# A change to a kernel

A Trainium2 kernel in raw Bass. Each change is traced through the code before it is run; then its result is given, and at the end why.

## The inputs

From the reference program:

~~~python
kernel_name = 'mk_seq_preln_d1_jaxref_r4_c3c013'
~~~

The reference program's inputs, by name, type and shape:

~~~text
L0_attn_x: float32 [4, 2048, 512]
L0_attn_time_maa_k: float32 [1, 1, 512]
L0_attn_time_maa_v: float32 [1, 1, 512]
L0_attn_time_maa_r: float32 [1, 1, 512]
L0_attn_time_maa_g: float32 [1, 1, 512]
L0_attn_time_decay: float32 [32, 1]
L0_attn_time_faaaa: float32 [32, 1]
L0_attn_Wr: float32 [512, 512]
L0_attn_Wk: float32 [512, 512]
L0_attn_Wv: float32 [512, 512]
L0_attn_Wg: float32 [512, 512]
L0_attn_Wo: float32 [512, 512]
L0_attn_gamma: float32 [512]
L0_attn_beta: float32 [512]
L0_ffn_W0: float32 [2048, 512]
L0_ffn_bias0: float32 [2048]
L0_ffn_W1: float32 [512, 2048]
L0_ffn_bias1: float32 [512]
~~~

## The kernel

This version passes the check below. Parts that the changes do not touch are left out, as marked.

~~~python
from contextlib import ExitStack
import numpy as np
import concourse.bass as bass
from concourse import mybir
F32, F16, I32 = mybir.dt.float32, mybir.dt.float16, mybir.dt.int32
ALU = mybir.AluOpType
ACT = mybir.ActivationFunctionType
AX = mybir.AxisListType
P = 128
C = 512
H, N = 32, 16
G = C // P
HID = 2048
Q = 64
BT, NT = 256, 2
NCH = BT // Q
T = 2048
NH = HID // P
UNITS = 16
RING = 5
LN_EPS = 1e-5
GN_EPS = 1e-5 * 144
KS = 2.0 ** 10
ATT_S = 2.0 ** -5
STATE_S = 2.0 ** -7
YG_S = 2.0 ** -1
EXP_BITS = 0x7F800000
RSQRT_MAGIC = 0x5F3759DF
def due(count):
    return not isinstance(count, int) or count > 0
RSQRT_STEPS = 11
# ... lines 32 to 45 left out
PASSES = ((0, 0), (0, 1), (1, 0))
STACK_PER = 16 * 3
K_, R_, V_, G_, O_ = range(5)
ORDER = (K_, R_, V_, G_, O_)
PIECES = 8
PREPARED_AT = (("R1", "V0", "V1", "X1", "G0", "sc1", "G1", "sc2"),
               ("V0", "V1", "X1", "G0", "sc1", "G1", "sc2", "sc3"))
SQRT_BIAS = 0x1FC00000
POW2_PER = 7
def piece(n, place):
    return PIECES * n + PREPARED_AT[n].index(place) if n < 2 and place in PREPARED_AT[n] else None
def rows(t):
    return slice(P * t, P * t + P)
def by_head(ap):
    return ap.rearrange("p (h d) -> p h d", h=H)
def program(nc, ctx, a, consts, x, out, wd, nb):
    def sb(name, shape, dt=F32, own=ctx):
        return own.enter_context(nc.sbuf_tensor(name, shape, dt))
    def ps(name, shape, dt=F32):
        return ctx.enter_context(nc.psum_tensor(name, shape, dt))
    def sem(name):
        return ctx.enter_context(nc.semaphore(name))
# ... lines 68 to 71 left out
    def x_rows(x, n):
        return x[NT * n:NT * n + NT, :, :].rearrange("t p c -> p t c")
    ident = sb("ident", [P, P])
    WT = sb("WT", [P, 5, 2, G, C], F16)
# ... lines 76 to 106 left out
    B = ps("B", [P, C])
# ... lines 108 to 123 left out
    s_vh, s_vl, s_vw, s_vwh, s_vwl, s_kN, s_tg, s_gT = (
        sem(f"s_{v}") for v in ("vh", "vl", "vw", "vwh", "vwl", "kN", "tg", "gT"))
    s_sc, s_am, s_ah, s_al, s_av, s_in, s_kv, s_km, s_S, s_wsf, s_Sh, s_Sl, s_yi, s_y = (
        sem(f"s_{v}") for v in ("sc", "am", "ah", "al", "av", "in", "kv", "km", "S", "wsf", "Sh", "Sl", "yi", "y"))
    s_sq, s_gs, s_gn, s_yn, s_yT, s_af, s_yg, s_ygh, s_ygl, s_Wo, s_x1, s_zero = (
# ... lines 129 to 131 left out
    LN_STEPS = 2 * NT + 2 + RSQRT_STEPS
    LN_PER, GN_PER = 2 + RSQRT_STEPS, 1 + RSQRT_STEPS
# ... lines 134 to 154 left out
    def dve_dx(eng, n):
        eng.wait_ge(s_xT, NT * (n + 1))
        eng.wait_ge(s_carry, n + 1)
        eng.tensor_tensor(dx[:, :, :], xnT[:, :, 0:BT], xnT[:, :, 1:BT + 1], ALU.subtract).then_inc(s_dx, 1)
    def dve_mix(eng, n, m, g):
        if g == 0:
            if m == 0:
                eng.wait_ge(s_dx, n + 1)
            before = 4 * n + m - 1
            if due(before):
                eng.wait_ge(s_ml, before)
        last = eng.scalar_tensor_tensor(out=mixf[:, m % 2, g, :], in0=dx[:, g, :], scalar=maa[:, m, g:g + 1],
                                        in1=xnT[:, g, 1:BT + 1], op0=ALU.mult, op1=ALU.add)
        if g == G - 1:
            last.then_inc(s_mix, 1)
    def act_norm(eng, n):
        eng.wait_ge(s_ln, LN_PER * (n + 1))
        for t in range(NT):
            eng.activation(xa[:, t, :], xa[:, t, :], ACT.Identity, bias=ln_n[:, t:t + 1],
                           scale=ln_r[:, t:t + 1]).then_inc(s_xn, 1)
    def act_xT(eng, n):
        if due(n):
            eng.wait_ge(s_dx, n)
            eng.wait_ge(s_mix, 4 * n)
        eng.wait_ge(s_carry, n + 1)
        for t in range(NT):
            eng.wait_ge(s_X, NT * n + t + 1)
            src = T32 if t else B[:, :]
            eng.activation(xnT[:, :, 1 + P * t:1 + P * t + P], src.rearrange("p (g t) -> p g t", g=G),
                           ACT.Copy).then_inc(s_xT, 1)
    def act_mix_hi(eng, n, m):
        eng.wait_ge(s_mix, 4 * n + m + 1)
        if m >= 2:
            eng.wait_ge((s_pK, s_pR)[m - 2], 2 * n + 2)
        elif due(2 * n):
            eng.wait_ge((s_pV, s_pG)[m], 2 * n)
        eng.activation(mix[:, m % 2, 0, :, :], mixf[:, m % 2, :, :], ACT.Copy).then_inc(s_mh, 1)
    def mix_lo(eng, n, m):
        eng.wait_ge(s_mh, 4 * n + m + 1)
        eng.tensor_tensor(mix[:, m % 2, 1, :, :], mixf[:, m % 2, :, :], mix[:, m % 2, 0, :, :],
                          ALU.subtract).then_inc(s_ml, 1)
    def pe_X(eng, n, t):
        eng.wait_ge(s_xn, NT * n + t + 1)
        dst = T32 if t else B
        for g in range(G):
            tr = eng.transpose(dst[:, rows(g)], xa[:, t, rows(g)], ident[:, :])
        tr.then_inc(s_X, 1)
    def place_of(j):
        if j < RING:
            return ring[:, j, :, :].rearrange("p k e -> p (k e)")
        if j < RING + 2:
            return hT[:, 8 * (j - RING):8 * (j - RING) + 8, :].rearrange("p k t -> p (k t)")
        return x1[:, 1, :, :].rearrange("p t c -> p (t c)").bitcast(F16)
    def raw_piece(j):
        return place_of(j).bitcast(F32)
    def parts_of(j):
        return place_of(j).rearrange("p (k e) -> p k e", k=2)
    def sp_raw(eng, n, j):
        if n == 0:
            source = W0[2 * P * j:2 * P * (j + 1), :]
        else:
            eng.wait_ge(s_stash[j], 16)
            source = W1[:, 2 * P * j:2 * P * (j + 1)]
        source = source.rearrange("(b p) c -> p b c", p=P)
        eng.dma_start(raw_piece(j).rearrange("p (b c) -> p b c", b=2 if n == 0 else G), source).then_inc(s_raw[j], 16)
# ... lines 220 to 237 left out
    def prepare():
# ... lines 239 to 245 left out
        dist, after, same = (tabs[:, Q * k:Q * k + Q] for k in range(3))
# ... lines 247 to 255 left out
        tp = own.enter_context(nc.psum_tensor("tp", [P, 3, 2, C], F32))
        landed = [own.enter_context(nc.semaphore(f"landed{u}")) for u in range(5)]
        s_tab, s_sum, s_all, s_tr, s_hi, s_lo = (
            own.enter_context(nc.semaphore(f"s_{v}")) for v in ("tab", "sum", "all", "tr", "hi", "lo"))
        s_scl = [own.enter_context(nc.semaphore(f"s_scl{u}")) for u in range(5)]
        nq = NT * 8
        def full(u):
            return 16 * G if u in (K_, R_) else 16
        def load(eng, u):
            if u in (K_, R_):
                source = weights[u].rearrange("(b q e) c -> b e q c", b=G, q=4)
                for b in range(G):
                    eng.dma_start(raw[:, u, b, :], source[b]).then_inc(landed[u], 16)
            else:
                eng.dma_start(raw[:, u, :, :], weights[u].rearrange("(b p) c -> p b c", p=P)).then_inc(landed[u], 16)
        def act_square(eng, u):
            eng.wait_ge(landed[u], full(u))
            if due(ORDER.index(u)):
                eng.wait_ge(s_sum, ORDER.index(u))
            eng.activation(junk[:, :], raw[:, u, :, :].rearrange("p b c -> p (b c)"), ACT.Square,
                           accum_out=sums[:, u:u + 1]).then_inc(s_sum, 1)
        def pool_most(eng, u):
            eng.wait_ge(s_sum, ORDER.index(u) + 1)
            eng.partition_all_reduce(sums[:, u:u + 1], sums[:, u:u + 1], P,
                                     bass.bass_isa.ReduceOp.max).then_inc(s_all, 1)
        def dve_scale(eng, u):
            eng.wait_ge(s_all, ORDER.index(u) + 1)
            for k in range(POW2_PER - 1):
                dve_power(eng, k, s_scl[u], 0, sums[:, u:u + 1], rho[:, u:u + 1], scl[:, u:u + 1])
            eng.wait_ge(s_scl[u], POW2_PER - 1)
        def act_hi(eng, u):
            eng.wait_ge(s_scl[u], POW2_PER - 1)
            for half in range(2):
                at = 2 * ORDER.index(u) + half
                eng.wait_ge(s_tr, at + 1)
                eng.activation(WT[:, u, 0, 2 * half:2 * half + 2, :], tp[:, at % 3, :, :], ACT.Identity,
                               scale=scl[:, u:u + 1]).then_inc(s_hi, 1)
        def dve_lo(eng, u):
            for half in range(2):
                at = 2 * ORDER.index(u) + half
                two = slice(2 * half, 2 * half + 2)
                eng.wait_ge(s_hi, at + 1)
                eng.scalar_tensor_tensor(out=WT[:, u, 1, two, :], in0=tp[:, at % 3, :, :], scalar=scl[:, u:u + 1],
                                         in1=WT[:, u, 0, two, :], op0=ALU.mult, op1=ALU.subtract).then_inc(s_lo, 1)
        def act_exps(eng):
            eng.wait_ge(s_n, 8)
            for q in range(nq):
                eng.activation(wmask[:, q, :], dist, ACT.Exp, scale=ep[:, q:q + 1]).then_inc(s_x, 1)
            eng.activation(wb[:, :], wb[:, :], ACT.Exp).then_inc(s_x, 1)
            eng.activation(wk[:, :], wk[:, :], ACT.Exp).then_inc(s_x, 1)
            eng.activation(ws[:, :], ec[:, :], ACT.Exp, scale=-float(Q)).then_inc(s_x, 1)
# ... lines 307 to 392 left out
                                if u == V_:
                                    tr = eng.matmul(dst, src, centring[:, :], start=True, stop=True)
                                else:
                                    tr = eng.transpose(dst, src, ident[:, :])
                        tr.then_inc(s_tr, 1)
            @block.scalar
            def _(eng):
                eng.dma_start(en[:, :], decay.rearrange("h o -> (h o)").partition_broadcast(P)).then_inc(s_tab, 16)
                eng.dma_start(tabs[:, :], consts["tabs"]).then_inc(s_tab, 16)
                eng.dma_start(un[:, :], bonus.rearrange("h o -> (h o)").partition_broadcast(P)).then_inc(s_tab, 16)
                eng.wait_ge(s_tab, 48)
                eng.activation(en[:, :], en[:, :], ACT.Exp).then_inc(s_e0, 1)
                act_norm(eng, 0)
                act_xT(eng, 0)
                act_square(eng, K_)
                act_square(eng, R_)
                act_mix_hi(eng, 0, 0)
                act_hi(eng, K_)
                act_mix_hi(eng, 0, 1)
                act_square(eng, V_)
                act_hi(eng, R_)
                act_square(eng, G_)
                act_hi(eng, V_)
                act_square(eng, O_)
                act_hi(eng, G_)
                act_exps(eng)
                act_hi(eng, O_)
            @block.gpsimd
            def _(eng):
                pool_most(eng, K_)
                pool_most(eng, R_)
                mix_lo(eng, 0, 0)
                mix_lo(eng, 0, 1)
                for u in (V_, G_, O_):
                    pool_most(eng, u)
            @block.vector
            def _(eng):
                for k in range(LN_STEPS):
                    dve_ln(eng, 0, k)
                eng.memset(xnT[:, :, 0:1], 0.0).then_inc(s_carry, 1)
                dve_exponents(eng)
                eng.wait_ge(s_maa, 64)
                dve_dx(eng, 0)
                for m in range(2):
                    for g in range(G):
                        dve_mix(eng, 0, m, g)
                for u in ORDER:
                    dve_scale(eng, u)
                    dve_lo(eng, u)
                dve_tables(eng)
        own.close()
    prepare()
    kT = sb("kT", [P, 2, G, BT], F16)
    rT = sb("rT", [P, 2, G, BT], F16)
    kx = sb("kx", [P, 4, G, BT], F16)
    rx = sb("rx", [P, 4, G, BT], F16)
    vbd = sb("vbd", [P, NT, 2, 2, 2, C // 2], F16)
    kN = sb("kN", [P, 2, G, NT, P], F16)
    vN = sb("vN", [P, NT, 2, 2, C // 2], F16)
    vw32 = sb("vw32", [P, C])
    vw = sb("vw", [P, NT, 2, C], F16)
    gT = sb("gT", [P, G, BT])
    att32 = sb("att32", [P, 2, C])
    att = sb("att", [P, 2, 2, 2 * C], F16)
    kv = sb("kv", [P, C])
    S = sb("S", [P, C])
    Shl = sb("Shl", [P, 2, 2, C], F16)
    yi = sb("yi", [P, C])
    ysq = yi
    y = sb("y", [P, NT, C])
    gn_s, gn_a, gn_r, gn_t = (sb(f"gn_{c}", [P, NT, H]) for c in "sart")
    ygT = sb("ygT", [P, G, BT])
    yg = sb("yg", [P, 2, G, BT], F16)
    f_bn = sb("f_bn", [P, NT, 6])
    f_mv = sb("f_mv", [P, NT, 2])
    fl_a, fl_r, fl_t, fl_n = (sb(f"fl_{c}", [P, NT]) for c in "artn")
    xh = sb("xh", [P, NT, C], F16)
    xT = sb("xT", [P, NT, G, P], F16)
    e16 = sb("e16", [P, NT, C], F16)
    sc = ps("sc", [P, 2, C])
    Y = ps("Y", [P, 2, C])
    F = ps("F", [P, 2, C])
    def in_step(n):
        return n < nb, 1 <= n <= nb, 2 <= n <= nb + 1, n + 1 < nb, 3 <= n <= nb + 2
    def act_piece_square(eng, n, j):
        q = PIECES * n + j
        eng.wait_ge(s_raw[j], 16 * (n + 1))
        if due(q):
            eng.wait_ge(s_psq, q)
        eng.activation(xh[:, :, :].rearrange("p t c -> p (t c)"), raw_piece(j), ACT.Square,
                       accum_out=f_sum[:, q:q + 1]).then_inc(s_psq, 1)
    def pool_piece_most(eng, k):
        if k < 2:
            eng.wait_ge(s_psq, 4 * k + 4)
            most = f_sum[:, 4 * k:4 * k + 4]
        else:
            eng.wait_ge(s_pm, 1)
            most = f_most[:, :]
        eng.partition_all_reduce(most, most, P, bass.bass_isa.ReduceOp.max).then_inc(s_pall, 1)
    def dve_piece_most(eng):
        eng.wait_ge(s_psq, 2 * PIECES)
        eng.tensor_reduce(f_most[:, :], f_sum[:, PIECES:2 * PIECES], AX.X, ALU.max).then_inc(s_pm, 1)
    def dve_piece_scale(eng, k):
        eng.wait_ge(s_pall, k + 1)
        at = slice(4 * k, 4 * k + 4) if k < 2 else slice(PIECES, PIECES + 1)
        most = f_sum[:, at] if k < 2 else f_most[:, :]
        for i in range(POW2_PER):
            dve_power(eng, i, s_pscl, POW2_PER * k, most, f_rho[:, at], f_scl[:, at])
    def piece_scale(q):
        k = q // 4 if q < PIECES else 2
        at = q if q < PIECES else PIECES
        return f_scl[:, at:at + 1], POW2_PER * k + POW2_PER - 1
    def pe_prepare(eng, n, place):
        q = piece(n, place)
        if q is None:
            return
        j = q % PIECES
        eng.wait_ge(s_raw[j], 16 * (n + 1))
        if due(q):
            eng.wait_ge(s_plo, q)
        for i in range(2):
            for b in range(G):
                if n == 0:
                    src = raw_piece(j)[:, C * i + P * b:C * i + P * b + P]
                else:
                    src = raw_piece(j)[:, 2 * P * b + P * i:2 * P * b + P * i + P]
                tr = eng.transpose(F[:, i, rows(b)], src, ident[:, :])
        tr.then_inc(s_ptr, 1)
    def act_prepare(eng, n, place):
        q = piece(n, place)
        if q is None:
            return
        scale, made = piece_scale(q)
        eng.wait_ge(s_pscl, made)
        eng.wait_ge(s_ptr, q + 1)
        eng.wait_ge(s_psq, PIECES * n + q % PIECES + 1)
        eng.activation(parts_of(q % PIECES)[:, :, 0:C], F[:, :, :], ACT.Identity, scale=scale).then_inc(s_phi, 1)
    def dve_prepare(eng, n, place):
        q = piece(n, place)
        if q is None:
            return
        scale, made = piece_scale(q)
        eng.wait_ge(s_pscl, made)
        eng.wait_ge(s_phi, q + 1)
        parts = parts_of(q % PIECES)
        eng.scalar_tensor_tensor(out=parts[:, :, C:2 * C], in0=F[:, :, :], scalar=scale, in1=parts[:, :, 0:C],
                                 op0=ALU.mult, op1=ALU.subtract).then_inc(s_plo, 1)
    def sp_prepared(eng, q):
        eng.wait_ge(s_plo, q + 1)
        j = q % PIECES
        eng.dma_start(wd[q].rearrange("p (k e) -> p k e", k=2), parts_of(j)).then_inc(s_stash[j], 16)
    def pe_project_T(eng, out, w, n, m, half):
        for gg in range(2):
            g = 2 * half + gg
            for i, (a, b) in enumerate(PASSES):
                for kk in range(G):
                    mm = eng.matmul(out[:, gg * BT:(gg + 1) * BT], WT[:, w, a, kk, rows(g)],
                                    mix[:, m % 2, b, kk, :], start=(i == 0 and kk == 0), stop=(i == 2 and kk == G - 1))
        return mm
    def pe_mixed(eng, n, m):
        eng.wait_ge(s_ml, 4 * n + m + 1)
        eng.wait_ge(s_mh, 4 * n + m + 1)
    def pe_K(eng, n, half):
        if due(n):
            eng.wait_ge(s_am, 8 * (n - 1) + 7 + half)
        pe_project_T(eng, sc[:, half, :], K_, n, 0, half).then_inc(s_pK, 1)
    def pe_R(eng, n, half):
        if half == 0:
            if due(n - 1):
                eng.wait_ge(s_x1, NT * (n - 1))
            pe_project_T(eng, B, R_, n, 1, 0).then_inc(s_pR, 1)
        else:
            if due(NCH * n):
                eng.wait_ge(s_km, NCH * n)
            pe_project_T(eng, T32, R_, n, 1, 1).then_inc(s_pR, 1)
    def pe_V(eng, n, t):
        if due(NT * n):
            eng.wait_ge(s_yi if t else s_y, NT * n)
        for i, (a, b) in enumerate(PASSES):
            for kk in range(G):
                mm = eng.matmul(Y[:, t, :], mix[:, 0, a, kk, rows(t)], WT[:, V_, b, kk, :],
                                start=(i == 0 and kk == 0), stop=(i == 2 and kk == G - 1))
        mm.then_inc(s_pV, 1)
    def pe_yT(eng, n):
        p = n - 1
        if n < nb:
            eng.wait_ge(s_kl, 2 * n + 2)
        else:
            eng.wait_ge(s_am, 8 * nb)
        for t in range(NT):
            eng.wait_ge(s_yn, NT * p + t + 1)
            for g in range(G):
                tr = eng.transpose(sc[:, t, rows(g)], y[:, t, rows(g)], ident[:, :])
            tr.then_inc(s_yT, 1)
    def pe_scores(eng, n, c):
        if c == 0:
            eng.wait_ge(s_kx, STACK_PER * (n + 1))
            eng.wait_ge(s_rx, STACK_PER * (n + 1))
            if due(n):
                eng.wait_ge(s_af, G * n)
        for x in range(2):
            if c:
                eng.wait_ge(s_am, 8 * n + 2 * (c - 1) + x + 1)
            for gg in range(2):
                g = 2 * x + gg
                for q in range(4):
                    for p in range(2):
                        head = slice(Q * p, Q * p + Q)
                        mm = eng.matmul(sc[Q * p:Q * p + Q, x, gg * BT + Q * q:gg * BT + Q * q + Q],
                                        kx[head, q, g, Q * c:Q * c + Q], rx[head, q, g, Q * c:Q * c + Q],
                                        start=True, stop=True)
            mm.then_inc(s_sc, 1)
    def pe_att_v(eng, n, t):
        if t:
            eng.wait_ge(s_y, NT * n + 1)
        else:
            eng.wait_ge(s_vl, NT * n + 1)
        eng.wait_ge(s_vbd[t], 64 * (n + 1))
        eng.wait_ge(s_al, 8 * n + 4 * t + 4)
        for q in range(16):
            for i, (a, b) in enumerate(PASSES):
                for cc in range(2):
                    mm = eng.matmul(Y[Q * cc:Q * cc + Q, 0, 2 * N * q:2 * N * (q + 1)],
                                    att[:, cc, a, Q * q:Q * q + Q], vbd[:, t, cc, b, :, N * q:N * q + N],
                                    start=(i == 0), stop=(i == 2))
                    if q == 15 and i == 2:
                        mm.then_inc(s_av, 1)
    def pe_from_state(eng, n, t):
        eng.wait_ge(s_km, NCH * n + 2 * t + 2)
        if n == 0 and t == 0:
            eng.wait_ge(s_zero, 2)
        if due(NCH * n + 2 * t + 1):
            eng.wait_ge(s_Sl, NCH * n + 2 * t + 1)
        for g in range(G):
            for i, (a, b) in enumerate(PASSES):
                for cc in range(2):
                    at = P * t + Q * cc
                    mm = eng.matmul(Y[Q * cc:Q * cc + Q, 1, rows(g)], rT[:, a, g, at:at + Q],
                                    Shl[:, cc, b, rows(g)], start=(i == 0), stop=(i == 2))
                    if g == G - 1 and i == 2:
                        mm.then_inc(s_in, 1)
    def pe_kv(eng, n, t, ahead):
        if t == 0:
            if ahead:
                eng.wait_ge(s_xT, NT * (n + 2))
            else:
                eng.wait_ge(s_rl, 2 * n + 2)
            eng.wait_ge(s_vl, NT * n + 2)
        else:
            eng.wait_ge(s_km, NCH * n + 1)
            eng.wait_ge(s_yi, NT * n + 1)
        eng.wait_ge(s_vwl, NT * n + t + 1)
        eng.wait_ge(s_vwh, NT * n + t + 1)
        eng.wait_ge(s_kN, 16 * (n + 1))
        for g in range(G):
            for i, (a, b) in enumerate(PASSES):
                for cc in range(2):
                    part = slice(Q * cc, Q * cc + Q)
                    dst = Y[:, 1, rows(g)] if cc else T32[:, rows(g)]
                    mm = eng.matmul(dst, kN[part, a, g, t, :], vw[part, t, b, rows(g)],
                                    start=(i == 0), stop=(i == 2))
                    if g == G - 1 and i == 2:
                        mm.then_inc(s_kv, 1)
    def pe_G(eng, n, half, ahead):
        if half == 0:
            pe_mixed(eng, n, 3)
            eng.wait_ge(s_rl, 2 * n + 1)
            if ahead:
                eng.wait_ge(s_xT, NT * (n + 1) + 1)
        else:
            eng.wait_ge(s_gT, 2 * n + 1)
        pe_project_T(eng, B, G_, n, 3, half).then_inc(s_pG, 1)
    def pe_Wo(eng, n, t):
        p = n - 1
        if t == 0:
            if n < nb:
                eng.wait_ge(s_gT, 2 * n + 2)
            if due(p):
                eng.wait_ge(s_x1, NT * p)
        else:
            eng.wait_ge(s_x1, NT * p + 1)
        eng.wait_ge(s_ygl, NT * p + t + 1)
        for i, (a, b) in enumerate(PASSES):
            for kk in range(G):
                mm = eng.matmul(B[:, :], yg[:, a, kk, rows(t)], WT[:, O_, b, kk, :],
                                start=(i == 0 and kk == 0), stop=(i == 2 and kk == G - 1))
        mm.then_inc(s_Wo, 1)
    def pe_up(eng, n, j):
        f = n - 2
        use = UNITS * f + j
        eng.wait_ge(s_w[use % RING], 16 * (use // RING + 1))
        if j == 0:
            eng.wait_ge(s_fx, 16 * (f + 1))
        if j >= 2:
            eng.wait_ge(s_h, NH * f + 2 * (j - 2) + 2)
        elif due(f):
            eng.wait_ge(s_e, NT * (f - 1) + j + 1)
        else:
            eng.wait_ge(s_plo, 2 * PIECES)
        for i in range(2):
            for a in range(2):
                for kk in range(G):
                    mm = eng.matmul(F[:, j % 2, i * BT:(i + 1) * BT],
                                    ring[:, use % RING, i, a * C + kk * P:a * C + (kk + 1) * P], xT[:, :, kk, :],
                                    start=(kk == 0 and a == 0), stop=(kk == G - 1 and a == 1))
        mm.then_inc(s_up, 1)
    def pe_down(eng, f, j):
        use = UNITS * f + 8 + j
        eng.wait_ge(s_w[use % RING], 16 * (use // RING + 1))
        if j == 0:
            eng.wait_ge(s_h, NH * (f + 1))
        for i in range(2):
            k = 2 * j + i
            for t in range(NT):
                for a in range(2):
                    mm = eng.matmul(F[:, t, :], hT[:, k, rows(t)], ring[:, use % RING, i, a * C:(a + 1) * C],
                                    start=(k == 0 and a == 0), stop=(k == NH - 1 and a == 1))
        mm.then_inc(s_dn, 1)
    def pe_step(eng, n):
        att_n, tail, ff, ahead, late = in_step(n)
        if att_n:
            pe_mixed(eng, n, 0)
            pe_K(eng, n, 0)
        if late:
            pe_down(eng, n - 3, 4)
        if att_n:
            pe_K(eng, n, 1)
        if late:
            pe_down(eng, n - 3, 5)
        if att_n:
            pe_mixed(eng, n, 1)
            pe_R(eng, n, 0)
        if late:
            pe_down(eng, n - 3, 6)
        if att_n:
            pe_R(eng, n, 1)
            pe_prepare(eng, n, "R1")
        if late:
            pe_down(eng, n - 3, 7)
        if att_n:
            pe_mixed(eng, n, 2)
            pe_V(eng, n, 0)
            pe_prepare(eng, n, "V0")
        if ff:
            pe_up(eng, n, 0)
        if att_n:
            pe_V(eng, n, 1)
            pe_prepare(eng, n, "V1")
        if ff:
            pe_up(eng, n, 1)
        if tail:
            pe_yT(eng, n)
        if ff:
            pe_up(eng, n, 2)
        if ahead:
            eng.wait_ge(s_rl, 2 * n + 1)
            pe_X(eng, n + 1, 0)
            eng.wait_ge(s_rl, 2 * n + 2)
            pe_X(eng, n + 1, 1)
            pe_prepare(eng, n, "X1")
        if ff:
            pe_up(eng, n, 3)
        if att_n:
            pe_scores(eng, n, 0)
            pe_kv(eng, n, 0, ahead)
            pe_G(eng, n, 0, ahead)
            pe_prepare(eng, n, "G0")
        if ff:
            pe_up(eng, n, 4)
        if att_n:
            pe_scores(eng, n, 1)
            pe_prepare(eng, n, "sc1")
        if ff:
            pe_up(eng, n, 5)
        if att_n:
            pe_G(eng, n, 1, ahead)
            pe_prepare(eng, n, "G1")
        if ff:
            pe_up(eng, n, 6)
        if att_n:
            pe_att_v(eng, n, 0)
            pe_from_state(eng, n, 0)
            pe_scores(eng, n, 2)
            pe_prepare(eng, n, "sc2")
        if ff:
            pe_up(eng, n, 7)
        if tail:
            pe_Wo(eng, n, 0)
        if att_n:
            pe_kv(eng, n, 1, ahead)
        if ff:
            pe_down(eng, n - 2, 0)
        if att_n:
            pe_scores(eng, n, 3)
            pe_prepare(eng, n, "sc3")
        if ff:
            pe_down(eng, n - 2, 1)
        if tail:
            pe_Wo(eng, n, 1)
        if ff:
            pe_down(eng, n - 2, 2)
        if att_n:
            pe_att_v(eng, n, 1)
            pe_from_state(eng, n, 1)
        if ff:
            pe_down(eng, n - 2, 3)
    def dve_lo(eng, projected, dst, half):
        g2 = slice(2 * half, 2 * half + 2)
        return eng.scalar_tensor_tensor(out=dst[:, 1, g2, :], in0=projected.rearrange("p (g t) -> p g t", g=2),
                                        scalar=1.0 / KS, in1=dst[:, 0, g2, :], op0=ALU.mult, op1=ALU.subtract)
    def dve_K_lo(eng, n, half):
        eng.wait_ge(s_kh, 2 * n + half + 1)
        dve_lo(eng, sc[:, half, :], kT, half).then_inc(s_kl, 1)
    def dve_R_lo(eng, n, half):
        eng.wait_ge(s_rh, 2 * n + half + 1)
        dve_lo(eng, T32 if half else B[:, :], rT, half).then_inc(s_rl, 1)
    def dve_variance(eng, n, t):
        eng.wait_ge(s_sq, NT * n + t + 1)
        eng.tensor_reduce(gn_s[:, t, :], by_head(ysq[:, :]), AX.X, ALU.add).then_inc(s_gs, 1)
    def dve_normalize(eng, n, k):
        if k == 0:
            dve_variance(eng, n, 1)
        elif k == 1:
            eng.wait_ge(s_gs, NT * n + NT)
            eng.tensor_scalar(gn_a[:, :, :], gn_s[:, :, :], 1.0 / N, gn_eps[:, 0:1], ALU.mult, ALU.add).then_inc(s_gn, 1)
        elif k < 2 + RSQRT_STEPS:
            at = GN_PER * n + 1
            if k == 2:
                eng.wait_ge(s_gn, at)
            rsqrt_step(eng, k - 2, s_gn, at, gn_a[:, :, :], gn_r[:, :, :], gn_t[:, :, :])
        elif k < 2 + RSQRT_STEPS + NT:
            t = k - 2 - RSQRT_STEPS
            if t == 0:
                eng.wait_ge(s_gn, GN_PER * (n + 1))
            eng.tensor_tensor(by_head(y[:, t, :]), by_head(y[:, t, :]),
                              gn_r[:, t, :].unsqueeze(2).to_broadcast([P, H, N]), ALU.mult).then_inc(s_yn, 1)
    def dve_gated(eng, n):
        eng.wait_ge(s_af, G * (n + 1))
        for t in range(NT):
            eng.tensor_tensor(ygT[:, :, rows(t)], ygT[:, :, rows(t)], gT[:, :, rows(t)], ALU.mult).then_inc(s_yg, 1)
    def dve_residual(eng, n, t):
        eng.wait_ge(s_xr[n % 2], 16 * (n // 2 + 1))
        eng.wait_ge(s_Wo, NT * n + t + 1)
        eng.scalar_tensor_tensor(out=x1[:, n % 2, t, :], in0=B[:, :], scalar=out_scale[:, 0:1],
                                 in1=x1[:, n % 2, t, :], op0=ALU.mult, op1=ALU.add).then_inc(s_x1, 1)
    def dve_carry(eng, n):
        eng.wait_ge(s_mix, 4 * n)
        eng.tensor_scalar(xnT[:, :, 0:1], xnT[:, :, BT:BT + 1], flag[:, n:n + 1], None, ALU.mult).then_inc(s_carry, 1)
    def dve_vw(eng, n, t):
        eng.wait_ge(s_pV, NT * n + t + 1)
        if due(NT * n + t):
            eng.wait_ge(s_vwl, NT * n + t)
        eng.tensor_tensor(by_head(vw32[:, :]), by_head(Y[:, t, :]), wk[:, :].unsqueeze(2).to_broadcast([P, H, N]),
                          ALU.mult).then_inc(s_vw, 1)
    def dve_V_lo(eng, n, t):
        eng.wait_ge(s_vh, NT * n + t + 1)
        for p in range(2):
            last = eng.scalar_tensor_tensor(
                out=vN[:, t, 1, p, :].rearrange("p (q d) -> p q d", d=N),
                in0=Y[:, t, :].rearrange("p (q a d) -> p a q d", a=2, d=N)[:, p], scalar=1.0 / KS,
                in1=vN[:, t, 0, p, :].rearrange("p (q d) -> p q d", d=N), op0=ALU.mult, op1=ALU.subtract)
        last.then_inc(s_vl, 1)
    def dve_weigh(eng, n, c):
        for x in range(2):
            eng.wait_ge(s_sc, 8 * n + 2 * c + x + 1)
            if due(8 * n + 2 * c - 1 + x):
                eng.wait_ge(s_al, 8 * n + 2 * c - 1 + x)
            eng.tensor_tensor(att32[:, x, :], sc[:, x, :], wmask[:, 8 * x:8 * x + 8, :].rearrange("p q i -> p (q i)"),
                              ALU.mult).then_inc(s_am, 1)
    def dve_weights_lo(eng, n, c):
        for x in range(2):
            eng.wait_ge(s_ah, 8 * n + 2 * c + x + 1)
            eng.tensor_tensor(att[:, c % 2, 1, C * x:C * x + C], att32[:, x, :], att[:, c % 2, 0, C * x:C * x + C],
                              ALU.subtract).then_inc(s_al, 1)
    def dve_state(eng, n, c):
        eng.wait_ge(s_kv, NCH * n + c + 1)
        dst = kv[:, :].rearrange("p (g c) -> p g c", g=G)
        src = (Y[:, 1, :] if c % 2 else T32).rearrange("p (g c) -> p g c", g=G)
        mask = headmask[:, :].unsqueeze(1).to_broadcast([P, G, P])
        if c < NCH - 1:
            eng.tensor_tensor(dst, src, mask, ALU.mult).then_inc(s_km, 1)
        else:
            eng.scalar_tensor_tensor(out=dst, in0=src, scalar=flag[:, n + 1:n + 2], in1=mask,
                                     op0=ALU.mult, op1=ALU.mult).then_inc(s_km, 1)
        eng.wait_ge(s_km, NCH * n + c + 1)
        fading = ws
        if c == NCH - 1:
            eng.wait_ge(s_wsf, n + 1)
            fading = wsf
        if due(NCH * n + c):
            eng.wait_ge(s_Sl, NCH * n + c)
        else:
            eng.wait_ge(s_zero, 1)
        for g in range(G):
            last = eng.scalar_tensor_tensor(out=S[:, rows(g)], in0=S[:, rows(g)], scalar=fading[:, g:g + 1],
                                            in1=kv[:, rows(g)], op0=ALU.mult, op1=ALU.add)
        last.then_inc(s_S, 1)
    def dve_gate(eng, n, half):
        eng.wait_ge(s_tg, 2 * n + half + 1)
        g2 = slice(2 * half, 2 * half + 2)
        eng.scalar_tensor_tensor(out=gT[:, g2, :], in0=gT[:, g2, :], scalar=1.0,
                                 in1=B[:, :].rearrange("p (g t) -> p g t", g=2),
                                 op0=ALU.add, op1=ALU.mult).then_inc(s_gT, 1)
    def dve_take_y(eng, n, t):
        eng.wait_ge(s_in, NCH * n + 2 * t + 2)
        eng.wait_ge(s_av, NCH * n + 2 * t + 2)
        if due(NT * n + t):
            eng.wait_ge(s_gs, NT * n + t)
        eng.tensor_tensor(by_head(yi[:, :]), by_head(Y[:, 1, :]), wb[:, :].unsqueeze(2).to_broadcast([P, H, N]),
                          ALU.mult).then_inc(s_yi, 1)
        eng.wait_ge(s_yi, NT * n + t + 1)
        if due(NT * n):
            eng.wait_ge(s_yT, NT * n)
        eng.tensor_tensor(y[:, t, :], Y[:, 0, :], yi[:, :], ALU.add).then_inc(s_y, 1)
    def dve_fln(eng, f):
        eng.wait_ge(s_x1, NT * (f + 1))
        for t in range(NT):
            eng.bn_stats(f_bn[:, t, :], x1[:, f % 2, t, :]).then_inc(s_fbn, 1)
        for t in range(NT):
            eng.wait_ge(s_fbn, 2 * NT * f + t + 1)
            eng.bn_aggr(f_mv[:, t, :], f_bn[:, t, :]).then_inc(s_fbn, 1)
        eng.wait_ge(s_fbn, 2 * NT * (f + 1))
        eng.tensor_scalar(fl_a[:, :], f_mv[:, :, 1], LN_EPS, None, ALU.add).then_inc(s_fln, 1)
        at = LN_PER * f + 1
        eng.wait_ge(s_fln, at)
        for k in range(RSQRT_STEPS):
            rsqrt_step(eng, k, s_fln, at, fl_a[:, :], fl_r[:, :], fl_t[:, :])
        eng.wait_ge(s_fln, at + RSQRT_STEPS)
        eng.scalar_tensor_tensor(out=fl_n[:, :], in0=f_mv[:, :, 0], scalar=-1.0, in1=fl_r[:, :],
                                 op0=ALU.mult, op1=ALU.mult).then_inc(s_fln, 1)
    def dve_e(eng, f):
        eng.wait_ge(s_dn, 8 * (f + 1))
        for t in range(NT):
            if due(NT * (f - 1) + t + 1):
                eng.wait_ge(s_o, NT * (f - 1) + t + 1)
            eng.scalar_tensor_tensor(out=e16[:, t, :], in0=F[:, t, :], scalar=f_rho[:, PIECES:PIECES + 1], in1=b1[:, :],
                                     op0=ALU.mult, op1=ALU.add).then_inc(s_e, 1)
    def dve_step(eng, n):
        att_n, tail, ff, ahead, late = in_step(n)
        if not att_n:
            dve_e(eng, n - 3)
        for k in range(LN_STEPS):
            if ahead:
                dve_ln(eng, n + 1, k)
            if att_n:
                if k < 4:
                    dve_mix(eng, n, 2, k)
                elif k in (6, 13):
                    dve_K_lo(eng, n, (6, 13).index(k))
                if 7 <= k < 11:
                    dve_mix(eng, n, 3, k - 7)
            if tail and k < 2 + RSQRT_STEPS + NT:
                dve_normalize(eng, n - 1, k)
        if att_n:
            mix_lo(eng, n, 2)
            dve_R_lo(eng, n, 0)
            dve_R_lo(eng, n, 1)
            if n == 0:
                dve_piece_scale(eng, 0)
            if n == 1:
                dve_piece_most(eng)
            dve_prepare(eng, n, "R1")
            if late:
                dve_e(eng, n - 3)
            dve_vw(eng, n, 0)
            if ahead:
                dve_carry(eng, n + 1)
            eng.tensor_scalar(wsf[:, :], ws[:, :], flag[:, n + 1:n + 2], None, ALU.mult).then_inc(s_wsf, 1)
            dve_V_lo(eng, n, 0)
            if n == 1:
                dve_piece_scale(eng, 2)
            dve_prepare(eng, n, "V0")
            mix_lo(eng, n, 3)
            dve_vw(eng, n, 1)
            dve_V_lo(eng, n, 1)
            if n == 0:
                dve_piece_scale(eng, 1)
            dve_prepare(eng, n, "V1")
        if tail:
            dve_gated(eng, n - 1)
        if ahead:
            dve_dx(eng, n + 1)
        if att_n:
            dve_prepare(eng, n, "X1")
            dve_weigh(eng, n, 0)
            dve_state(eng, n, 0)
            dve_weights_lo(eng, n, 0)
            dve_gate(eng, n, 0)
            dve_prepare(eng, n, "G0")
            dve_weigh(eng, n, 1)
            if ahead:
                for g in range(2):
                    dve_mix(eng, n + 1, 0, g)
            dve_weights_lo(eng, n, 1)
            dve_prepare(eng, n, "sc1")
            if ahead:
                for g in range(2, G):
                    dve_mix(eng, n + 1, 0, g)
            dve_state(eng, n, 1)
            if ahead:
                mix_lo(eng, n + 1, 0)
            dve_gate(eng, n, 1)
            dve_prepare(eng, n, "G1")
            if ahead:
                for g in range(G):
                    dve_mix(eng, n + 1, 1, g)
            dve_take_y(eng, n, 0)
            dve_weigh(eng, n, 2)
        if ahead:
            mix_lo(eng, n + 1, 1)
        if att_n:
            dve_weights_lo(eng, n, 2)
            dve_prepare(eng, n, "sc2")
            dve_variance(eng, n, 0)
        if tail:
            dve_residual(eng, n - 1, 0)
        if att_n:
            dve_state(eng, n, 2)
            dve_weigh(eng, n, 3)
            dve_weights_lo(eng, n, 3)
            dve_prepare(eng, n, "sc3")
            dve_state(eng, n, 3)
        if tail:
            dve_residual(eng, n - 1, 1)
            dve_fln(eng, n - 1)
        if att_n:
            dve_take_y(eng, n, 1)
    def act_project_hi(eng, projected, at, dst, half, src, made):
        eng.wait_ge(projected, at)
        eng.activation(dst[:, 0, 2 * half:2 * half + 2, :], src.rearrange("p (g t) -> p g t", g=2), ACT.Copy,
                       scale=1.0 / KS).then_inc(made, 1)
    def act_K_hi(eng, n, half):
        if due(n) and half == 0:
            eng.wait_ge(s_kx, STACK_PER * n)
            eng.wait_ge(s_kN, 16 * n)
        act_project_hi(eng, s_pK, 2 * n + half + 1, kT, half, sc[:, half, :], s_kh)
    def act_R_hi(eng, n, half):
        if due(n) and half == 0:
            eng.wait_ge(s_rx, STACK_PER * n)
            eng.wait_ge(s_in, NCH * n)
        act_project_hi(eng, s_pR, 2 * n + half + 1, rT, half, T32 if half else B[:, :], s_rh)
    def act_V_hi(eng, n, t):
        if due(n):
            eng.wait_ge(s_vbd[t], 64 * n)
        eng.wait_ge(s_vw, NT * n + t + 1)
        eng.activation(vN[:, t, 0, :, :].rearrange("p a (q d) -> p a q d", d=N),
                       Y[:, t, :].rearrange("p (q a d) -> p a q d", a=2, d=N), ACT.Copy, scale=1.0 / KS).then_inc(s_vh, 1)
    def act_vw_hi(eng, n, t):
        if due(NCH * n):
            eng.wait_ge(s_kv, NCH * n)
        eng.wait_ge(s_vw, NT * n + t + 1)
        eng.activation(vw[:, t, 0, :], vw32[:, :], ACT.Copy).then_inc(s_vwh, 1)
    def act_gated(eng, n):
        eng.wait_ge(s_yT, NT * (n + 1))
        if due(NT * n):
            eng.wait_ge(s_ygl, NT * n)
        for g in range(G):
            eng.activation(ygT[:, g, :].rearrange("p (t i) -> p t i", t=NT), sc[:, :, rows(g)],
                           ACT.Identity, bias=bet[:, g:g + 1], scale=gam[:, g:g + 1]).then_inc(s_af, 1)
    def act_gated_hi(eng, n):
        if due(NT * n):
            eng.wait_ge(s_Wo, NT * n)
        for t in range(NT):
            eng.wait_ge(s_yg, NT * n + t + 1)
            eng.activation(yg[:, 0, :, rows(t)], ygT[:, :, rows(t)], ACT.Copy).then_inc(s_ygh, 1)
    def act_weights_hi(eng, n, c):
        if due(NCH * n + c - 1):
            eng.wait_ge(s_av, NCH * n + c - 1)
        for x in range(2):
            eng.wait_ge(s_am, 8 * n + 2 * c + x + 1)
            eng.activation(att[:, c % 2, 0, C * x:C * x + C], att32[:, x, :], ACT.Copy).then_inc(s_ah, 1)
    def act_state_hi(eng, n, c):
        eng.wait_ge(s_S, NCH * n + c + 1)
        if due(NCH * n + c):
            eng.wait_ge(s_in, NCH * n + c)
        eng.activation(Shl[:, (c + 1) % 2, 0, :], S[:, :], ACT.Copy).then_inc(s_Sh, 1)
    def act_gate(eng, n, half):
        eng.wait_ge(s_pG, 2 * n + half + 1)
        if due(NT * n):
            eng.wait_ge(s_yg, NT * n)
        eng.activation(gT[:, 2 * half:2 * half + 2, :], B[:, :].rearrange("p (g t) -> p g t", g=2), ACT.Tanh,
                       scale=half_rho_g[:, 0:1]).then_inc(s_tg, 1)
    def act_square(eng, n, t):
        eng.wait_ge(s_y, NT * n + t + 1)
        eng.activation(ysq[:, :], y[:, t, :], ACT.Square).then_inc(s_sq, 1)
    def act_fnorm(eng, f):
        eng.wait_ge(s_fln, LN_PER * (f + 1))
        if due(f):
            eng.wait_ge(s_fx, 16 * f)
        for t in range(NT):
            eng.activation(xh[:, t, :], x1[:, f % 2, t, :], ACT.Identity, bias=fl_n[:, t:t + 1],
                           scale=fl_r[:, t:t + 1]).then_inc(s_xh, 1)
# ... lines 1085 to 1197 left out
    def pool_gated_lo(eng, n):
        for t in range(NT):
            eng.wait_ge(s_ygh, NT * n + t + 1)
            eng.tensor_tensor(yg[:, 1, :, rows(t)], ygT[:, :, rows(t)], yg[:, 0, :, rows(t)],
                              ALU.subtract).then_inc(s_ygl, 1)
    def pool_state_lo(eng, n, c):
        eng.wait_ge(s_Sh, NCH * n + c + 1)
        b = (c + 1) % 2
        eng.tensor_tensor(Shl[:, b, 1, :], S[:, :], Shl[:, b, 0, :], ALU.subtract).then_inc(s_Sl, 1)
    def pool_o(eng, f):
        for t in range(NT):
            eng.wait_ge(s_e, NT * f + t + 1)
            eng.tensor_tensor(x1[:, f % 2, t, :], e16[:, t, :], x1[:, f % 2, t, :], ALU.add).then_inc(s_o, 1)
# ... lines 1211 to 1229 left out
    def sp_weights(eng, use):
        if use >= UNITS * nb:
            return
        gone = use - RING
        if gone >= 0:
            f, i = gone // UNITS, gone % UNITS
            if i < 8:
                eng.wait_ge(s_up, 8 * f + i + 1)
            else:
                eng.wait_ge(s_dn, 8 * f + i - 7)
        eng.dma_start(ring[:, use % RING, :, :], wd[use % UNITS].rearrange("p (k e) -> p k e", k=2)).then_inc(
            s_w[use % RING], 16)
    def sp_stack(eng, dst, src, which, landed):
        for i in range(3):
            eng.dma_start(dst[i:P:4, :, :, :], src[:, PASSES[i][which], :, :]).then_inc(landed, 16)
    def sp_kx(eng, n):
        if due(8 * n):
            eng.wait_ge(s_sc, 8 * n)
        eng.wait_ge(s_kl, 2 * n + 2)
        sp_stack(eng, kx, kT, 0, s_kx)
    def sp_k_tokens(eng, n):
        if due(NCH * n):
            eng.wait_ge(s_kv, NCH * n)
        eng.wait_ge(s_kl, 2 * n + 2)
        eng.dma_start_transpose(kN[:, :, :, :, :].rearrange("p a g t c -> p (a g t) c"),
                                kT[:, :, :, :].rearrange("p a g t -> p (a g t)")).then_inc(s_kN, 16)
    def sp_fx(eng, f):
        eng.wait_ge(s_xh, NT * (f + 1))
        if due(f):
            eng.wait_ge(s_up, 8 * f)
        eng.dma_start_transpose(xT[:, :, :, :].rearrange("p t g c -> p (t g) c"),
                                xh[:, :, :].rearrange("p t c -> p (t c)")).then_inc(s_fx, 16)
    def sp_rx(eng, n):
        eng.wait_ge(s_rl, 2 * n + 2)
        sp_stack(eng, rx, rT, 1, s_rx)
    def sp_vbd(eng, n, t):
        eng.wait_ge(s_vl, NT * n + t + 1)
        if due(NCH * (n - 1) + 2 * t + 2):
            eng.wait_ge(s_av, NCH * (n - 1) + 2 * t + 2)
        for c in range(2):
            for p in range(2):
                eng.dma_start(vbd[Q * p:Q * p + Q, t, c, :, p, :], vN[Q * c:Q * c + Q, t, :, p, :]).then_inc(s_vbd[t], 16)
    def sp_step(eng, n):
        att_n, tail, ff, ahead, late = in_step(n)
        use = UNITS * (n - 2) - 4 + RING - 1
# ... lines 1275 to 1340 left out
        def _(eng):
            eng.wait_ge(s_zero, 3)
            for n in steps:
                sp_step(eng, n)
            eng.wait_ge(s_st, 16 * nb)
        @block.tensor
        def _(eng):
            for n in steps:
                pe_step(eng, n)
        @block.vector
        def _(eng):
            for n in steps:
                dve_step(eng, n)
        @block.scalar
        def _(eng):
            for n in steps:
                act_step(eng, n)
        @block.gpsimd
        def _(eng):
            eng.memset(S[:, :], 0.0).then_inc(s_zero, 1)
            eng.memset(Shl[:, 0, :, :].rearrange("p a c -> p (a c)").bitcast(F32), 0.0).then_inc(s_zero, 1)
            for t in (kx, rx):
                eng.memset(t[:, :, :, :].rearrange("p q g t -> p (q g t)").bitcast(F32), 0.0)
            eng.memset(vbd[:, :, :, :, :, :].rearrange("p t c a b d -> p (t c a b d)").bitcast(F32), 0.0).then_inc(s_zero, 1)
            for n in steps:
                pool_step(eng, n)
def build(nc, a, consts, wd, out):
    tiles = lambda v: v.rearrange("b (t p) c -> (b t) p c", p=P)
    ntok = a["L0_attn_x"].shape[0] * a["L0_attn_x"].shape[1]
    with ExitStack() as ctx:
        program(nc, ctx, a, consts, tiles(a["L0_attn_x"]), tiles(out), wd, ntok // BT)
_INS = ['L0_attn_x', 'L0_attn_time_maa_k', 'L0_attn_time_maa_v', 'L0_attn_time_maa_r', 'L0_attn_time_maa_g',
# ... lines 1373 to 1387 left out
def kernel(**inputs):
# ... lines 1389 to 1392 left out
    for name in _INS:
        v = np.ascontiguousarray(inputs[name])
        arrays[f"in_{name}"] = v
        aps[name] = nc.dram_tensor(f"in_{name}", v.shape, mybir.dt.from_np(v.dtype), kind="ExternalInput").ap()
    for name, v in constants().items():
        v = np.ascontiguousarray(v)
        arrays[f"const_{name}"] = v
        consts[name] = nc.dram_tensor(f"const_{name}", v.shape, mybir.dt.from_np(v.dtype), kind="ExternalInput").ap()
    shape = inputs["L0_attn_x"].shape
    wd = nc.dram_tensor("w_dram", (UNITS, P, 4 * C), F16, kind="Internal").ap()
    out = nc.dram_tensor("out", shape, F32, kind="ExternalOutput").ap()
# ... lines 1404 to 1407 left out
~~~

## The check

Each version is built for the chip and then run in the instruction-level simulator with its race detector on. The run must end, and the outputs must be finite and agree with the reference within bounds. A version can fail by a data race, a semaphore race, a deadlock, NaN or inf, wrong values, a read of memory that it has not written, or a refusal by the build. The simulator fills memory that was never written with NaN and refuses most reads of bytes that still belong to an earlier tile. The race detector takes semaphore waits and drains, with what follows from them, as order. Queue order serves between TensorE's matmuls and transposes, except in the row-tile case below; on another engine it does not order a compute instruction's write after an earlier compute instruction's read, whatever the distance. It also counts as data races, when nothing orders them, two engines on one PSUM bank and 32-partition quadrant, reads included; two matmuls from different row tiles of one tiling mode into one bank and quadrant; and two Pool instructions in which different Q7 cores both read or both write the same 16 partitions, the cores being counted from each operand's start partition. A wait on an engine's compute instruction covers its earlier compute instructions. Most reads of SBUF or PSUM bytes last written under another tensor's name are refused, padding included.

## Change 1, to the kernel above

~~~diff
--- before.py
+++ after.py
@@ -590,18 +590,20 @@
             eng.wait_ge(s_rx, STACK_PER * (n + 1))
             if due(n):
                 eng.wait_ge(s_af, G * n)
-        for x in range(2):
-            if c:
-                eng.wait_ge(s_am, 8 * n + 2 * (c - 1) + x + 1)
+        if c:
+            eng.wait_ge(s_am, 8 * n + 2 * c)
+        for turn in range(2):
             for gg in range(2):
-                g = 2 * x + gg
                 for q in range(4):
                     for p in range(2):
+                        x = (turn + p) % 2
+                        g = 2 * x + gg
                         head = slice(Q * p, Q * p + Q)
                         mm = eng.matmul(sc[Q * p:Q * p + Q, x, gg * BT + Q * q:gg * BT + Q * q + Q],
                                         kx[head, q, g, Q * c:Q * c + Q], rx[head, q, g, Q * c:Q * c + Q],
                                         start=True, stop=True)
-            mm.then_inc(s_sc, 1)
+                        if turn == 1 and gg == 1 and q == 3:
+                            mm.then_inc(s_sc, 1)
     def pe_att_v(eng, n, t):
         if t:
             eng.wait_ge(s_y, NT * n + 1)
@@ -853,8 +855,8 @@
                 in1=vN[:, t, 0, p, :].rearrange("p (q d) -> p q d", d=N), op0=ALU.mult, op1=ALU.subtract)
         last.then_inc(s_vl, 1)
     def dve_weigh(eng, n, c):
+        eng.wait_ge(s_sc, 8 * n + 2 * c + 2)
         for x in range(2):
-            eng.wait_ge(s_sc, 8 * n + 2 * c + x + 1)
             if due(8 * n + 2 * c - 1 + x):
                 eng.wait_ge(s_al, 8 * n + 2 * c - 1 + x)
             eng.tensor_tensor(att32[:, x, :], sc[:, x, :], wmask[:, 8 * x:8 * x + 8, :].rearrange("p q i -> p (q i)"),
~~~

### Trace

1. Hunks.
 - `pe_scores`: the `x` loop becomes a `turn` loop with `x = (turn + p) % 2`. The per-`x` wait on `s_am` becomes one wait, `8 * n + 2 * c`, before all matmuls. The `s_sc` increment moves from the last matmul of each `x` to the two matmuls with `turn == 1`, `gg == 1`, `q == 3`. It touches PSUM `sc` (two banks), SBUF `kx` and `rx`, and semaphores `s_am` and `s_sc`.
 - `dve_weigh`: the wait on `s_sc` at `+ x + 1` becomes one wait at `8 * n + 2 * c + 2` before the loop. It touches `sc`, `att32`, `wmask`, `s_sc`, `s_al` and `s_am`.

2. Coverage of the scores. At turn 0, p=0 takes x=0 and p=1 takes x=1. At turn 1, p=0 takes x=1 and p=1 takes x=0. Each p therefore meets both x values once, with gg in 0..1 and q in 0..3, which is 2·2·4·2 = 32 matmuls as before. `g = 2 * x + gg` is computed after `x`, so the old (x, g, q, p) set is reproduced. For example, turn 1, p=1, gg=1, q=3 gives x=0, g=1, output `sc[64:128, 0, 448:512]` from `kx[64:128, 3, 1, ...]`, the element the old loop made at x=0. No address is lost or doubled.

3. Could two row tiles now write one bank and quadrant? The row tile comes from `head = slice(Q * p, Q * p + Q)`, and the output partitions from `sc[Q * p:Q * p + Q, x, ...]`. Row tile 0 writes only partitions 0-63 (quadrants 0, 1), and row tile 1 only 64-127 (quadrants 2, 3), in either bank. At the seam of the turns, p=1 wrote bank 1 on 64-127 and then p=0 writes bank 1 on 0-63: different quadrants. The Trainium skill's PSUM page says different quadrants of one bank may be accessed together; the danger it warns of, different row tiles in one bank and quadrant, does not arise here. In fact neighbouring matmuls now tend to lie in different banks.

4. Accumulation bits. Every matmul has `start=True, stop=True`. A start clears bits over bank × written quadrants, so a later q clears an earlier q's bits, but the data stay and nothing accumulates onto them. The order of x is thus immaterial to the values.

5. Counting `s_sc`. The condition `turn == 1 and gg == 1 and q == 3` is true for p=0 and p=1, so there are two increments per call, as before. For n=0: c=0 brings 2, c=1 brings 4, c=2 brings 6, c=3 brings 8. For n=1 the count runs from 8 to 16. `sp_kx` waits `8 * n`, still the whole of the earlier step.

6. Does one count mean something different? The first increment (p=0) follows row tile 0's last matmul, with x=1; the second (p=1) follows row tile 1's last, with x=0. Neither alone says that a given bank is complete. The printed readers are `dve_weigh`, which now waits for `8 * n + 2 * c + 2`, and `sp_kx`, which waits for 8n. Both need both increments of a call. Even if the two row tiles finished in the other order, the sum 2 would need both. At n=0, c=1 the wait is 4, and at c=3 it is 8. Row tile 0's increment covers its earlier matmuls, and row tile 1's covers its own.

7. Could a later call's increment meet `dve_weigh`'s wait? The call for c+1 starts after `s_am` reaches `8 * n + 2 * (c + 1)`, which `dve_weigh(n, c)` raises after its wait. Across steps, the next `pe_scores(n + 1, 0)` follows `pe_K(n + 1, 0)` and `pe_K(n + 1, 1)`, whose last waits for `s_am` at `8 * n + 8`, so weigh c=3 is past. The increments cannot run ahead. `act_step` and part of `sp_step` are left out; whether they wait on `s_sc` is not printed.

8. The overwrite of `sc`. For c=1, n=0 the wait is `s_am` ≥ 2: both multiplies of c=0 have read `sc`. The old waits were 1 for x=0 and 2 for x=1, so the new one is the stronger of the two, placed ahead of bank 0 and bank 1 alike. For c=3, n=1 it is 8+6 = 14. That matters because turn 0 now opens on bank 0 and bank 1 together, and the single wait precedes both.

9. For c=0 no `s_am` wait exists, old or new. The former contents are K's projections or `pe_yT`'s transposes. `s_kx` at `STACK_PER * (n + 1)` follows `sp_kx`'s wait for `s_kl` at 2n+2, so both halves of `dve_K_lo` are done, and those follow `s_kh`, ACT's reads. With n≥1, `s_af` at `G * n` covers `act_gated`'s four reads of `sc`. All these waits stand before the `turn` loop, hence before bank 1's now earlier first write.

10. PSUM collision between TensorE and VectorE. Earlier, VectorE read bank 0 while bank 1 was being written. Now it reads neither until both increments have come, so nothing of `pe_scores` overlaps `dve_weigh` of the same c. `pe_K(n + 1, 0)` at `s_am` 8n+7 writes bank 0 while x=1 of bank 1 is read: separate banks, untouched by the change.

11. Deadlock. Does PE wait inside `pe_scores(c)` for something of weigh c? It waits for 8n+2c, raised by weigh c-1 alone. PE order: scores 0, kv 0, G 0, scores 1, G 1, att_v 0, from_state 0, scores 2. DVE order: weigh 0, state 0, lo 0, gate 0, weigh 1, lo 1, state 1, gate 1, take_y 0, weigh 2. Weigh 0 needs scores 0 complete; scores 1 needs weigh 0 complete, already behind on DVE. Weigh 1 needs `s_al` 8n+1 and 8n+2 from lo 0, earlier on the queue. Scores 3 waits for 8n+6 from weigh 2, which stands ahead of `dve_state(eng, n, 2)`. The delay of x=0's multiply feeds only `act_weights_hi`, and no scores matmul of that c depends on it. No cycle.

12. `kx` and `rx` reuse. The refill follows `s_sc` at 8n, which takes in both row tiles' last matmuls of c=3. `sp_rx` carries no `s_sc` wait of its own; its place in `sp_step` is in left-out lines, and the change does not alter what 8n covers.

13. Weighing. No value, bank, quadrant or count is disturbed; the waits are merged upward to the stronger of each pair. The riskiest new access is turn 0's early write to bank 1 by p=1, closed by `eng.wait_ge(s_am, 8 * n + 2 * c)` for c>0 and by the `s_kx` and `s_af` waits for c=0. Next is the half-complete meaning of the first increment, closed by the `+ 2` wait in `dve_weigh`. The version is expected to pass.

Verdict before the run: it passes the check (chance of passing: 93 in 100).

### Result

The version passed the check. It also gave the right result on a Trainium2 chip.

## Why change 1 passed

A near version failed with a data race:

~~~text
PsumBankConflict: PSUM bank conflict (core 0): DVE READ(sc) and the earlier PE WRITE(sc) both use PSUM bank 2, partitions 64-95, and nothing orders them: the earlier instruction is PE instruction #280 and engine DVE is only synchronized with PE instructions through #279.
Prior Instruction I-2812 :  PE Matmult out=[dt.float32@sc_set+65984:[[1024, 64], [1, 64]]] in=[dt.float16@rx_set+265472:[[4096, 64], [1, 64]], dt.float16@kx_set+265472:[[4096, 64], [1, 64]]] start_tensor_calc=True stop_tensor_calc=True tile_size=(64, 64) tile_position=(64, 64)  update:S[s_sc]++1
[cut]
~~~

From that version to this one:

~~~diff
--- before.py
+++ after.py
@@ -856,6 +856,6 @@
         last.then_inc(s_vl, 1)
     def dve_weigh(eng, n, c):
+        eng.wait_ge(s_sc, 8 * n + 2 * c + 2)
         for x in range(2):
-            eng.wait_ge(s_sc, 8 * n + 2 * c + x + 1)
             if due(8 * n + 2 * c - 1 + x):
                 eng.wait_ge(s_al, 8 * n + 2 * c - 1 + x)
~~~

Moving `turn` outermost changes what one `s_sc` increment certifies. Before the change, the first increment followed all of x=0. Now it follows the turn 1 matmul with `p == 0`, which has x=1. The last write to x=0 is the next matmul, p=1, gg=1, q=3, which carries the second increment. `dve_weigh` reads `sc[:, 0, :]` first, so it is safe only through `eng.wait_ge(s_sc, 8 * n + 2 * c + 2)`.

The near version kept `+ x + 1` inside the loop, which asks for only one increment at x=0. Its message fits: the PE write has `tile_position=(64, 64)`, and offset 65984 is 64·1024 + 448, partition 64 of x=0, columns 448 to 511. DVE was synchronized through #279, and this write is #280, so the second increment is the one missing.

The deciding rule comes from the check and the message: VectorE and TensorE on one bank and quadrant must be ordered. The Trainium skill's PSUM page gives the same hazard on the chip. In the other direction, `eng.wait_ge(s_am, 8 * n + 2 * c)` keeps both multiplies of c-1 ahead of turn 0, which opens on both banks. Row tiles do not collide, since p fixes both row tile and output quadrants.

The trace in hindsight. The forecast was right. Step 6 decided it: the `+ 2` wait needs both increments. The near run confirms that the first alone does not cover x=0.

Step 6 is false in "Neither alone says that a given bank is complete": the first increment sits on the last write to x=1, and a wait on it covers the earlier PE matmuls, so it does certify x=1. Only x=0 needs the second, which follows every matmul of the call.

Step 11 is false in "feeds only `act_weights_hi`": `dve_weights_lo` also reads `att32`, and `pe_K`, `pe_scores` and `pe_yT` wait on `s_am`; its no-cycle finding still stands.

Step 13 ranks turn 0's early bank 1 write above the half-complete increment; the near run broke on the latter.

Steps 7 and 12 touch left-out lines of `act_step` and `sp_step`; the pass settles those doubts for the simulator, and the chip gave the right result.

To carry over. When matmuls that share a semaphore are reordered, re-derive which outputs each increment certifies, and check every consumer's wait value against the last write to the bank it reads.
